# First group's attention: part of the head sums moved from the Vector engine to matmuls, with new PE and ACT schedules for the opening slots

A Trainium2 kernel in raw Bass, reviewed for correctness before it was run.

## The reference

~~~python
import numpy as np
import jax
import jax.numpy as jnp
def _softmax(x, axis=-1):
    return jax.nn.softmax(x, axis=axis)
def _gelu(x):
    return jax.nn.gelu(x, approximate=True)
def _silu(x):
    return jax.nn.silu(x)
def _sigmoid(x):
    return jax.nn.sigmoid(x)
def _layernorm(x, axis=-1, eps=1e-05):
    m = jnp.mean(x, axis=axis, keepdims=True)
    v = jnp.var(x, axis=axis, keepdims=True)
    return (x - m) / jnp.sqrt(v + eps)
def _scatter_add(tgt, idx, src, axis=0):
    return tgt.at[idx].add(src)
def _segment_sum(src, seg, n):
    return jax.ops.segment_sum(src, seg, n)
kernel_name = 'mk_flamingo_gated_d1_seqx_r4_f3299b'
def setup_inputs(seed: int=0):
    np.random.seed(seed)
    _w = jnp.asarray
    def _rec_inputs():
        import jax
        import jax.numpy as jnp
        _rk = jax.random.key(seed)
        x = -0.0003929 + 0.9999 * jax.random.normal(jax.random.fold_in(_rk, 1), (16, 256, 256), jnp.float32)
        _lenS = 256 - jax.random.randint(jax.random.fold_in(_rk, 7), (16,), 0, max(1, 256 // 4) + 1, jnp.int32)
        _lenS2 = 256 - jax.random.randint(jax.random.fold_in(_rk, 8), (16,), 0, max(1, 256 // 4) + 1, jnp.int32)
        _ctx_1024P = jax.random.normal(jax.random.fold_in(_rk, 11), (16, 16, 256), jnp.float32)
        _ctx_1024c = jax.random.dirichlet(jax.random.fold_in(_rk, 511), 0.3 * jnp.ones((16,), jnp.float32), (16, 256))
        _ctx_1024t = jnp.einsum('bsk,bkd->bsd', _ctx_1024c, _ctx_1024P)
        _ctx_1024t = _ctx_1024t * jax.lax.rsqrt(jnp.mean(jnp.square(_ctx_1024t)) + 1e-12) * 0.953939
        ctx_1024 = 2.81802e-05 + 1.00001 * (_ctx_1024t + 0.3 * jax.random.normal(jax.random.fold_in(_rk, 611), (16, 256, 256), jnp.float32))
        _g = jax.random.normal(jax.random.fold_in(_rk, 9001), (2, 1), jnp.float32)
        _g = jnp.sign(_g) * jnp.maximum(jnp.abs(_g), 1.0) + (_g == 0) * 1.0
        g_xattn = _g[0]
        g_ffn = _g[1]
        return (x, ctx_1024, g_xattn, g_ffn)
    x, ctx_1024, g_xattn, g_ffn = _rec_inputs()
    def _L0_xattn_setup():
        import jax, jax.numpy as jnp
        import numpy as np
        key = jax.random.key(seed)
        ks = jax.random.split(key, 6)
        B, S, D, H = (4, 1024, 256, 16)
        q = jax.random.normal(ks[0], (B, S, D), dtype=jnp.float32)
        encoder_output = jax.random.normal(ks[1], (B, S, D), dtype=jnp.float32)
        W_kv = jax.random.normal(ks[2], (2 * D, D), dtype=jnp.float32) * 0.02
        b_kv = jax.random.normal(ks[3], (2 * D,), dtype=jnp.float32) * 0.02
        W_out = jax.random.normal(ks[4], (D, D), dtype=jnp.float32) * 0.02
        b_out = jax.random.normal(ks[5], (D,), dtype=jnp.float32) * 0.02
        return {'q': q, 'encoder_output': encoder_output, 'W_kv': W_kv, 'b_kv': b_kv, 'W_out': W_out, 'b_out': b_out, 'heads': H}
    _L0_xattn_all = _L0_xattn_setup()
    _L0_xattn_in = {k: v for k, v in _L0_xattn_all.items() if k in ('W_kv', 'b_kv', 'W_out', 'b_out')}
    del _L0_xattn_all
    def _L0_ffn_setup():
        import jax, jax.numpy as jnp
        import numpy as np
        NUM_EXPERTS = 8
        EXPERT_CAPACITY = 2.0
        DIM = 256
        HIDDEN_DIM = 1024
        key = jax.random.key(seed)
        k_x, k_g, k_w1, k_w2 = jax.random.split(key, 4)
        n, t, d, f, e = (8, 256, DIM, HIDDEN_DIM, NUM_EXPERTS)
        x = jax.random.normal(k_x, (n, t, d), dtype=jnp.float32)
        gate_w = jax.random.normal(k_g, (e, d), dtype=jnp.float32) * 0.02
        w1 = jax.random.normal(k_w1, (e, d, f), dtype=jnp.float32) * 0.02
        w2 = jax.random.normal(k_w2, (e, f, d), dtype=jnp.float32) * 0.02
        return {'x': x, 'gate_w': gate_w, 'w1': w1, 'w2': w2}
    _L0_ffn_all = _L0_ffn_setup()
    _L0_ffn_in = {k: v for k, v in _L0_ffn_all.items() if k in ('gate_w', 'w1', 'w2')}
    del _L0_ffn_all
    return {'x': x, 'ctx_1024': ctx_1024, 'g_xattn': g_xattn, 'g_ffn': g_ffn, 'L0_xattn_W_kv': _L0_xattn_in['W_kv'], 'L0_xattn_b_kv': _L0_xattn_in['b_kv'], 'L0_xattn_W_out': _L0_xattn_in['W_out'], 'L0_xattn_b_out': _L0_xattn_in['b_out'], 'L0_ffn_gate_w': _L0_ffn_in['gate_w'], 'L0_ffn_w1': _L0_ffn_in['w1'], 'L0_ffn_w2': _L0_ffn_in['w2']}
def reference(x, ctx_1024, g_xattn, g_ffn, L0_xattn_W_kv, L0_xattn_b_kv, L0_xattn_W_out, L0_xattn_b_out, L0_ffn_gate_w, L0_ffn_w1, L0_ffn_w2):
    import jax
    import jax.numpy as jnp
    def _L0_xattn_ref(q, encoder_output, W_kv, b_kv, W_out, b_out, heads):
        import jax, jax.numpy as jnp
        import numpy as np
        B, S, D = q.shape
        d_k = D // heads
        kv = (encoder_output @ W_kv.T + b_kv).reshape(B, S, heads, d_k, 2)
        k = kv[..., 0]
        v = kv[..., 1]
        qh = q.reshape(B, S, heads, d_k)
        scale = jnp.sqrt(jnp.float32(d_k))
        scores = jnp.einsum('bshd,bstd->bsht', qh, k) / scale
        attn = jax.nn.softmax(scores, axis=-1)
        context = jnp.einsum('bsht,bstd->bshd', attn, v).reshape(B, S, D)
        return context @ W_out.T + b_out
    def _L0_ffn_ref(x, gate_w, w1, w2):
        import jax, jax.numpy as jnp
        import numpy as np
        NUM_EXPERTS = 8
        EXPERT_CAPACITY = 2.0
        DIM = 256
        HIDDEN_DIM = 1024
        n, t, d = x.shape
        e = gate_w.shape[0]
        k = int(EXPERT_CAPACITY * t / e)
        scores = jnp.einsum('ntd,ed->nte', x, gate_w)
        probs = jax.nn.softmax(scores, axis=-1)
        g, m = jax.lax.top_k(probs.transpose(0, 2, 1), k)
        batch_idx = jnp.arange(n)[:, None, None]
        xin = x[batch_idx, m]
        h = jnp.einsum('nekd,edf->nekf', xin, w1)
        h = jax.nn.gelu(h, approximate=False)
        h = jnp.einsum('nekf,efd->nekd', h, w2)
        out_tok = g[..., None] * h
        out = jnp.zeros((n, t, d), dtype=x.dtype).at[batch_idx, m].add(out_tok)
        return out
    x = x + jnp.tanh(g_xattn[0]) * _L0_xattn_ref(_layernorm(x, axis=-1), ctx_1024, L0_xattn_W_kv, L0_xattn_b_kv, L0_xattn_W_out, L0_xattn_b_out, 16)
    x = x + jnp.tanh(g_ffn[0]) * _L0_ffn_ref(_layernorm(x, axis=-1), L0_ffn_gate_w, L0_ffn_w1, L0_ffn_w2)
    return x
_drawn_inputs = setup_inputs
def setup_inputs(seed=0):
    import zlib
    import numpy as np
    out = dict(_drawn_inputs(seed))
    spreads = {}
    factors = {'ctx_1024': 2.744,
     'L0_xattn_W_kv': 2.747,
     'L0_xattn_b_kv': 8.0,
     'L0_xattn_W_out': 2.691,
     'L0_xattn_b_out': 3.543,
     'L0_ffn_gate_w': 3.43,
     'L0_ffn_w1': 3.051,
     'L0_ffn_w2': 2.97}
    for name, (base, spread) in spreads.items():
        noise = np.random.default_rng([zlib.crc32(name.encode()), seed]).standard_normal(out[name].shape)
        drawn = base * np.exp(spread * noise) if base else spread * noise
        out[name] = jnp.asarray(drawn.astype(out[name].dtype))
    for name, factor in factors.items():
        out[name] = (out[name] * factor).astype(out[name].dtype)
    return out
~~~

## The kernel before

This version passed the check below.

Parts that the change does not touch are left out, as marked.

~~~python
from contextlib import ExitStack
import concourse.bass as bass
from concourse import mybir
def flamingo_gated_block_kernel(nc, x, ctx_in, g_xattn, g_ffn, W_kv, b_kv, W_out, b_out, gate_w, w1, w2, out):
    fp32 = mybir.dt.float32
    bf16 = mybir.dt.bfloat16
    f32r = mybir.dt.float32r
    ALU = mybir.AluOpType
    ACT = mybir.ActivationFunctionType
    AX = mybir.AxisListType
    B, T, D = x.shape
    E, _, F = w1.shape
    P = 128
    H = 16
    DK = D // H
    CAP = 2 * T // E
    G = 4
    BG = B // G
    J = T // P
    TG = BG * J
    DC = D // P
    FC = F // P
    EP = E // 2
    HK, HC = 10, 11
    HP = H - min(HK, HC)
    BV = 2
    NR = TG + 2
    EPS = 1e-5
    assert 2 * CAP == P and TG == E and BG == 4
    x_t = x.rearrange("b (j p) c -> (b j) p c", p=P)
    c_t = ctx_in.rearrange("b (j p) c -> (b j) p c", p=P)
    o_t = out.rearrange("b (j p) c -> (b j) p c", p=P)
    x2_d = nc.dram_tensor("x2_scratch", [B * J, P, D], fp32).ap()
    Q = 4
    FQ = F // Q
    w1_q = w1.rearrange("e (c p) (q f) -> e q p c f", p=P, q=Q)
    w1x_d = nc.dram_tensor("w1_parts", [E * Q, P, 2, DC, FQ], fp32).ap()
    w2_d = w2.rearrange("e (f p) d -> e p f d", p=P)
    es = ExitStack()
    with es:
        def sb(name, shape, dt=fp32):
            return es.enter_context(nc.sbuf_tensor(name, shape, dt))
        def sb_overlaid(first, second):
            with nc.sbuf_tensor(*first) as one:
                pass
            return one, sb(*second)
        def sem(name):
            return es.enter_context(nc.semaphore(name))
# ... lines 49 to 76 left out
        S = sb("S", [P, H * DK])
# ... lines 78 to 108 left out
        xin = sb("xin", [P, 2, DC, E, BG, CAP], f32r)
        GT = sb("GT", [P, BG, EP, T])
        w1in, w1s = sb_overlaid(("w1in", [P, Q, 2, DC, FQ], fp32), ("w1s", [P, Q, 2, DC, FQ], f32r))
        w2l, w2s = sb_overlaid(("w2l", [P, 2, FC, D], f32r), ("w2s", [P, 2, FC, D], fp32))
        w2h = xnh
        hh = [xnl[:, :, :], hp1[:, 0:FC * BG * CAP].rearrange("p (f n) -> p f n", f=FC)]
        hl = Sel[:, :, :, :, :].rearrange("p (x y) j e s -> p x (y j e s)", x=2).rearrange("p x (f n) -> p x f n", f=FC)
        ys = sb("ys", [P, 2, 2, D])
        Y = sb("Y", [P, BG, EP, D])
        Gs = Y[:, :, :, :].rearrange("p b e t -> p b (e t)").rearrange("p b (j e s) -> p b j e s", j=J, e=E)
        w1raw = Y
        xr = sb("xr", [P, 4, D])
        bank = [es.enter_context(nc.psum_tensor(f"bank{i}", [P, 512], fp32)) for i in range(8)]
        KV, S0, S1, HB, YB = bank[0:2], bank[2], bank[3], bank[4:6], bank[6:8]
        XB = HB + [S1]
        CB = HB + YB
        rest_loaded = sem("rest_loaded")
        setup_loaded, setup_b, gates_loaded, gates_tanh = sem("setup_loaded"), sem("setup_b"), sem("gates_loaded"), sem("gates_tanh")
        ident_ready, consts_ready = sem("ident_ready"), sem("consts_ready")
        setup_t, setup_ev = sem("setup_t"), sem("setup_ev")
        bias_rows, bias_step, bias_moved = sem("bias_rows"), sem("bias_step"), sem("bias_moved")
        mv_set, grec_ready = sem("mv_set"), sem("grec_ready")
        x_loaded, c_loaded = sems("x_loaded", 4), sems("c_loaded", 2)
        ctT_psum, ctT_ready, kv_psum, kvs_ready = sem("ctT_psum"), sem("ctT_ready"), sem("kv_psum"), sem("kvs_ready")
# ... lines 133 to 143 left out
            sem("gstep"), sem("gexp_ready"), sem("pr_ready"), sem("prT_psum"), sem("work_ready"), sem("found8"),
            sem("removed8"), sem("mask_ready"), sem("cum_ready"), sem("posm_ready"))
        posT_psum, posT_ready, sel_ready = sem("posT_psum"), sem("posT_ready"), sem("sel_ready")
        w2h_ready, w2l_ready, hh_ready, hl_ready = sem("w2h_ready"), sem("w2l_ready"), sem("hh_ready"), sem("hl_ready")
        gs_ready, gsv_ready = sem("gs_ready"), sem("gsv_ready")
        gt_psum, gt_ready, xin_psum, xin_ready = sem("gt_psum"), sem("gt_ready"), sem("xin_psum"), sem("xin_ready")
        w1_loaded, w2_loaded = sems("w1_loaded", Q), sems("w2_loaded", 2)
        raw_loaded, high_made, low_psum, low_made, parts_stored = (
            sems("raw_loaded", Q), sem("high_made"), sem("low_psum"), sem("low_made"), sems("parts_stored", Q))
        minus_ready, w1_ready = sem("minus_ready"), sem("w1_ready")
        h_psum, h_ready, y_psum, y_ready = sem("h_psum"), sem("h_ready"), sem("y_psum"), sem("y_ready")
        y_moved = [sems("y_moved_even", 2), sems("y_moved_odd", 2)]
        comb_psum, fin_ready = sem("comb_psum"), sem("fin_ready")
        xr_loaded, out_stored = sems("xr_loaded", 4), sems("out_stored", 4)
        out_done = sem("out_done")
        block = es.enter_context(nc.Block())
        @block.sync
        def _(sp):
            def load_x(g, i):
# ... lines 163 to 166 left out
            def load_c(g, i):
# ... lines 168 to 170 left out
                sp.dma_start(ct[:, i % 2, :], c_t[bass.ds(t, 1)].rearrange("o p c -> p (o c)")).then_inc(c_loaded[i % 2], 16)
            def store_x2(g, i, known=False):
                t = g * TG + i
                if not known:
# ... lines 175 to 180 left out
            def load_raw(e, k):
                if e > 0:
                    sp.wait_ge(low_psum, Q * (e - 1) + k + 1)
                sp.dma_start(w1raw[:, k, 0:DC, :], w1_q[e, k]).then_inc(raw_loaded[k], 16)
            def store_parts(e, k):
                sp.wait_ge(low_made, Q * e + k + 1)
                sp.dma_start(w1x_d[Q * e + k], w1s[:, k].bitcast(fp32)).then_inc(parts_stored[k], 16)
            def load_w2(g, e):
                if not (isinstance(g, int) and g == 0 and e < 2):
# ... lines 190 to 207 left out
            def store_out(g, i):
                t = g * TG + i
                sp.wait_ge(fin_ready, t + 1)
                sp.dma_start(o_t[bass.ds(t, 1)].rearrange("o p c -> p (o c)"), xr[:, i % 4, :]).then_inc(out_stored[i] if i < 4 else out_done, 16)
            sp.dma_start(con[0:1, 0:D], b_kv.rearrange("(o a n) -> o a n", o=1, a=2)[:, 0, :]).then_inc(setup_b, 16)
            sp.dma_start(co[0:1, 0:D], b_kv.rearrange("(o a n) -> o a n", o=1, a=2)[:, 1, :]).then_inc(setup_b, 16)
            sp.dma_start(bias_row[0:1, 2 * D:3 * D], b_out.rearrange("(o n) -> o n", o=1)).then_inc(setup_b, 16)
            sp.dma_start(ct[:, 0, :], c_t[0]).then_inc(c_loaded[0], 16)
# ... lines 216 to 218 left out
            sp.dma_start(xt[:, 0, :], x_t[0]).then_inc(x_loaded[0], 16)
            sp.dma_start(gates[:, 0:1], g_xattn.rearrange("(a n) -> a n", a=1).broadcast_to([P, 1])).then_inc(gates_loaded, 16)
            sp.dma_start(gates[:, 1:2], g_ffn.rearrange("(a n) -> a n", a=1).broadcast_to([P, 1])).then_inc(gates_loaded, 16)
            load_x(0, 1)
# ... lines 223 to 282 left out
        def _(pool):
            def share(heads, in0, in1, dst, n_tree, done):
                full = [P, heads, DK, DK]
                in0, in1 = in0.unsqueeze(1).broadcast_to(full), in1.unsqueeze(2).broadcast_to(full)
                pv = prod_p[:, 0:heads * DK * DK].rearrange("p (h a b) -> p h a b", a=DK, b=DK)
                pool.tensor_tensor(pv, in0, in1, ALU.mult).then_inc(prodp_s, 1)
                pool.wait_ge(prodp_s, n_tree + 1)
                src = prod_p[:, 0:heads * DK * DK].rearrange("p (r b) -> p r b", b=DK)
# ... lines 291 to 293 left out
                    pool.tensor_tensor(nxt, src[:, :, 0:w], src[:, :, w:2 * w], ALU.add).then_inc(tree_s, 1)
                    pool.wait_ge(tree_s, 3 * n_tree + k + 1)
                    src = nxt
                pool.tensor_tensor(dst.rearrange("p (r b) -> p r b", b=1), src[:, :, 0:1], src[:, :, 1:2], ALU.add).then_inc(done, 1)
            def rsqrt(n):
                pool.wait_ge(ve_ready, n + 1)
                pool.tensor_tensor(rs[:, :], ve[:, :], neg_half[:, :], ALU.pow).then_inc(rs_ready, 1)
            def tile_of(g, i):
                t = g * TG + i
                qi = q[:, i % 2, :].rearrange("p (h d) -> p h d", d=DK)[:, HK:H, :]
                Kv = kvs[:, i % 2, 0:D].rearrange("p (t d) -> p t d", d=DK)
                Vv = kvs[:, i % 2, D:2 * D].rearrange("p (d t) -> p d t", t=DK)
                Ev = Ex[:, :].rearrange("p (h t) -> p h t", t=DK)[:, HC:H, :]
                pool.wait_ge(q_ready, t + 1)
                pool.wait_ge(kvs_ready, t + 1)
                if not (isinstance(g, int) and g == 0 and i == 0):
                    pool.wait_ge(Sc_ready, t)
                share(H - HK, Kv, qi, S[:, HK * DK:H * DK], 2 * t, Sp_done)
                rsqrt(NR * g + i + 1)
                pool.wait_ge(E_ready, t + 1)
                if not (isinstance(g, int) and g == 0 and i == 0):
                    pool.wait_ge(con_ready, t)
                share(H - HC, Vv, Ev, co[:, HC * DK:H * DK], 2 * t + 1, cop_done)
            def attention(g):
                for i in range(TG):
                    tile_of(g, i)
                rsqrt(NR * g + TG + 1)
            def gated_selection(g):
                for b in range(BG - BV):
                    pool.wait_ge(sel_ready, g * BG + b + 1)
                    for j in range(J):
                        ins = pool.tensor_tensor(Gs[:, b, j], Sel[:, b, j].bitcast(fp32), pr[:, j, b, :].unsqueeze(2).broadcast_to([P, E, CAP]), ALU.mult)
                    ins.then_inc(gs_ready, 1)
            pool.iota(iota1[:, :], pattern=[[1, CAP]], base=1, channel_multiplier=0,
                      allow_small_or_imprecise_dtypes=True).then_inc(consts_ready, 1)
            pool.memset(neg_half[:, :], -0.5).then_inc(consts_ready, 1)
            pool.memset(ident[:, :], 0.0).then_inc(ident_ready, 1)
            pool.wait_ge(ident_ready, 1)
            pool.affine_select(out=ident[:, :], in_=ident[:, :], compare_op=ALU.not_equal, fill=1.0,
                               base=0, pattern=[[-1, P]], channel_multiplier=1).then_inc(ident_ready, 1)
            pool.wait_ge(ident_ready, 2)
            pool.tensor_scalar(minus_ident[:, :], ident[:, :], -1.0, None, ALU.mult).then_inc(minus_ready, 1)
            pool.wait_ge(consts_ready, 2)
            rsqrt(0)
# ... lines 338 to 344 left out
        def _(dve):
            def first(g, i=0):
                return isinstance(g, int) and g == 0 and i == 0
            def wait_apart(sem, value):
                dve.wait_ge(sem, value)
                dve.memset(spare[:, :], 0.0)
            def products(heads, in0, in1, dst, n, done):
                full = [P, heads, DK, DK]
                in0, in1 = in0.unsqueeze(1).broadcast_to(full), in1.unsqueeze(2).broadcast_to(full)
                pv = prod_v[:, 0:heads * DK * DK].rearrange("p (h a b) -> p h a b", a=DK, b=DK)
                dve.tensor_tensor(pv, in0, in1, ALU.mult).then_inc(prodv_s, 1)
                dve.wait_ge(prodv_s, n + 1)
                dve.tensor_reduce(dst, prod_v[:, 0:heads * DK * DK].rearrange("p (r b) -> p r b", b=DK), axis=AX.X, op=ALU.add).then_inc(done, 1)
            def stats(g, i_x, i_x2):
                if i_x is not None:
                    t = g * TG + i_x
                    dve.wait_ge(x_loaded[i_x % 4], 16 * (g * (TG // 4) + i_x // 4) + 16)
                    dve.bn_stats(st1[:, :], xt[:, i_x % 4, :]).then_inc(st_x, 1)
                    wait_apart(st_x, t + 1)
                    dve.bn_aggr(mv[:, 0, :], st1[:, :]).then_inc(mv_ready, 1)
                if i_x2 is not None:
                    t = g * TG + i_x2
                    dve.wait_ge(x2_ready, t + 1)
# ... lines 368 to 373 left out
            def make_q(g, i):
                dve.tensor_scalar(q[:, i % 2, :], xt[:, i % 4, :], mv[:, 0, 0:1], rs[:, 0:1], ALU.subtract, ALU.mult).then_inc(q_ready, 1)
            def make_xn(g, i):
                if i == 0:
                    dve.wait_ge(xin_psum, 2 * DC * BG * g)
                dve.tensor_scalar(xn[:, i % 2, :], x2[:, i % 2, :], mv[:, 1, 0:1], rs[:, 1:2], ALU.subtract, ALU.mult).then_inc(xn_ready, 1)
            def split_xn(g, i):
                dve.wait_ge(xnh_ready, g * TG + i + 1)
                dve.tensor_tensor(xnl[:, i, :], xn[:, i % 2, :], xnh[:, i, :].bitcast(fp32), ALU.subtract).then_inc(xnl_ready, 1)
            def residual(g, i):
                t = g * TG + i
                dve.wait_ge(wo_psum, t + 1)
                if not (isinstance(g, int) and g == 0 and i < 2):
                    dve.wait_ge(x2_stored[i % 2], 16 * (g * (TG // 2) + i // 2))
                dve.scalar_tensor_tensor(x2[:, i % 2, :], S0[:, 0:D], tanh_g[:, 0:1], xt[:, i % 4, :],
                                         ALU.mult, ALU.add).then_inc(x2_ready, 1)
            def tile_of(g, i):
                t = g * TG + i
                kvp = KV[i % 2]
                Kp = kvp[:, 0:D].rearrange("p (t d) -> p t d", d=DK)
                Vp = kvp[:, D:2 * D].rearrange("p (d t) -> p d t", t=DK)
                qi = q[:, i % 2, :].rearrange("p (h d) -> p h d", d=DK)[:, 0:HK, :]
                Ev = Ex[:, :].rearrange("p (h t) -> p h t", t=DK)
                dve.wait_ge(kvs_ready, t + 1)
                dve.wait_ge(q_ready, t + 1)
                products(HK, Kp, qi, S[:, 0:HK * DK], 2 * t, Sv_done)
                if i > 0:
                    residual(g, i - 1)
                stats(g, i + 1 if i + 1 < TG else None, i - 1 if i > 0 else None)
                dve.wait_ge(Sp_done, t + 1)
                dve.wait_ge(Sv_done, t + 1)
                Sv = S[:, :].rearrange("p (h t) -> p h t", t=DK)
                dve.reduce_max(mx[:, :], Sv, AX.X).then_inc(mx_done, 1)
                dve.wait_ge(mx_done, t + 1)
                if not first(g, i):
                    dve.wait_ge(E_ready, t)
                dve.tensor_tensor(Sc[:, :].rearrange("p (h t) -> p h t", t=DK), Sv,
                                  mx[:, :].unsqueeze(2).broadcast_to([P, H, DK]), ALU.subtract).then_inc(Sc_ready, 1)
                dve.wait_ge(rs_ready, NR * g + i + 2)
                if i + 1 < TG:
                    if not (isinstance(g, int) and g == 0 and i == 0):
                        dve.wait_ge(cop_done, t)
                    make_q(g, i + 1)
                if i > 0:
                    make_xn(g, i - 1)
                dve.wait_ge(E_ready, t + 1)
                dve.tensor_reduce(den[:, :], Ev, axis=AX.X, op=ALU.add).then_inc(den_done, 1)
                products(HC, Vp, Ev[:, 0:HC, :], co[:, 0:HC * DK], 2 * t + 1, cov_done)
                if i > 0:
                    split_xn(g, i - 1)
                dve.wait_ge(den_done, t + 1)
                dve.reciprocal(rden[:, :], den[:, :]).then_inc(rden_done, 1)
                dve.wait_ge(rden_done, t + 1)
                dve.wait_ge(cop_done, t + 1)
                dve.wait_ge(cov_done, t + 1)
                if not first(g, i):
                    dve.wait_ge(coT_psum, t)
                dve.tensor_tensor(con[:, :].rearrange("p (h d) -> p h d", d=DK), co[:, :].rearrange("p (h d) -> p h d", d=DK),
                                  rden[:, :].unsqueeze(2).broadcast_to([P, H, DK]), ALU.mult).then_inc(con_ready, 1)
            def first_q(g):
                dve.wait_ge(rs_ready, NR * g + 1)
                make_q(g, 0)
            def end_attention(g):
                residual(g, TG - 1)
                stats(g, None, TG - 1)
# ... lines 439 to 441 left out
            def gate_softmax(g):
# ... lines 443 to 452 left out
                dve.wait_ge(grec_ready, g + 1)
                dve.tensor_tensor(v8(pr), v8(pe_), bc(grec), ALU.mult).then_inc(pr_ready, 1)
            sums_after = {4: 0, 6: 1}
            def choose_tokens(g, gl):
# ... lines 457 to 468 left out
                dve.wait_ge(mask_ready, g + 1)
                dve.tensor_tensor_scan(cum[:, :], ones_f[0:BG * E, :], mask[:, :], 0.0, ALU.mult, ALU.add).then_inc(cum_ready, 1)
                dve.wait_ge(cum_ready, g + 1)
                dve.tensor_tensor(posm[0:BG * E, :], cum[:, :], mask[:, :], ALU.mult).then_inc(posm_ready, 1)
                if gl is not None:
                    last_sum(gl, 2)
                    last_sum(gl, 3)
            def last_sum(g, i):
                dve.wait_ge(comb_psum, g * TG + i + 1)
                dve.wait_ge(xr_loaded[i % 4], 16 * (g * (TG // 4) + i // 4) + 16)
                dve.scalar_tensor_tensor(xr[:, i % 4, :], CB[i % 4][:, 0:D], tanh_g[:, 1:2], xr[:, i % 4, :],
                                         ALU.mult, ALU.add).then_inc(fin_ready, 1)
            def selection(g, gl):
                dve.wait_ge(posT_psum, g + 1)
# ... lines 483 to 485 left out
                for b in range(BG):
# ... lines 487 to 489 left out
                    for j in range(J):
                        ins = dve.tensor_tensor(Sel[:, b, j], iota1[:, :].unsqueeze(1).broadcast_to([P, E, CAP]),
                                                posT[:, j, b, :].unsqueeze(2).broadcast_to([P, E, CAP]), ALU.is_equal)
                    ins.then_inc(sel_ready, 1)
                if gl is not None:
                    last_sum(gl, 6)
# ... lines 496 to 569 left out
        def _(act):
            def copy(dst, src, done):
                act.activation(dst, src, ACT.Copy).then_inc(done, 1)
            def take_ctT(g, i):
                act.wait_ge(ctT_psum, g * TG + i + 1)
                copy(ctT[:, :, :].rearrange("p c t -> p (c t)"), S0[:, 0:D], ctT_ready)
            def take_kv(g, i):
                t = g * TG + i
                act.wait_ge(kv_psum, t + 1)
                if not (isinstance(g, int) and g == 0 and i < 2):
                    act.wait_ge(cop_done, t - 1)
                copy(kvs[:, i % 2, :], KV[i % 2][:, :], kvs_ready)
            def exponentials(g, i):
                t = g * TG + i
                act.wait_ge(Sc_ready, t + 1)
                if not (isinstance(g, int) and g == 0 and i == 0):
                    act.wait_ge(cov_done, t)
                    act.wait_ge(cop_done, t)
                act.activation(Ex[:, :], Sc[:, :], ACT.Exp, scale=DK ** -0.5).then_inc(E_ready, 1)
            def take_coT(g, i):
                act.wait_ge(coT_psum, g * TG + i + 1)
                copy(coT[:, :, :].rearrange("p c t -> p (c t)"), S1[:, 0:D], coT_ready)
            def round_xn(g, i):
                act.wait_ge(xn_ready, g * TG + i + 1)
                copy(xnh[:, i, :], xn[:, i % 2, :], xnh_ready)
            def take_xnT(g, i):
                act.wait_ge(xnT_psum, g * TG + i + 1)
                copy(xnT[:, :, :].rearrange("p c t -> p (c t)"), S1[:, 0:D], xnT_ready)
            def take_logits(g, i):
                act.wait_ge(lg_psum, g * TG + i + 1)
                copy(lg[:, i % J, i // J, :], S1[:, D:D + E], lg_ready)
            def gelu(g, e, k):
                act.wait_ge(h_psum, Q * (g * E + e) + k + 1)
                if e < 2 and k == 0:
                    act.wait_ge(gs_ready, (BG - BV) * (g + 1))
                    act.wait_ge(gsv_ready, BV * (g + 1))
                act.activation(hT[:, e % 2, 2 * k:2 * k + 2, :].rearrange("p f n -> p (f n)"), HB[k % 2][:, :], ACT.Gelu).then_inc(h_ready, 1)
            def take_y(g, e, pair):
                n = g * E + e
# ... lines 609 to 617 left out
            def type_w1(g, e, k):
                n = g * E + e
                act.wait_ge(w1_loaded[k], 16 * (n + 1))
                copy(w1s[:, k], w1in[:, k], w1_ready)
            def make_high(e, k):
                act.wait_ge(raw_loaded[k], 16 * (e + 1))
                if e > 0:
                    act.wait_ge(parts_stored[k], 16 * e)
                copy(w1s[:, k, 0], w1raw[:, k, 0:DC, :], high_made)
            def take_low(e, k):
                act.wait_ge(low_psum, Q * e + k + 1)
                copy(w1s[:, k, 1], CB[k][:, :].rearrange("p (c f) -> p c f", c=DC), low_made)
            def split_w1(e, ks):
                for k in ks:
                    make_high(e, k)
                for k in ks:
                    take_low(e, k)
            def take_GT(g, b):
                for j in range(J):
                    act.wait_ge(gt_psum, J * (g * BG + b) + j + 1)
                    copy(GT[:, b, :, P * j:P * (j + 1)], YB[j][:, :].rearrange("p (e t) -> p e t", e=EP), gt_ready)
            def begin_experts(g):
                for b in range(BG):
                    take_xin(g, b)
                    if b > 0 and not isinstance(g, int):
                        take_GT(g, b - 1)
# ... lines 644 to 647 left out
            def slots(ga, gf):
                for s in range(TG):
# ... lines 650 to 660 left out
                            take_GT(gf, BG - 1)
                        if s > 0:
                            type_w1(gf, s, 2)
                    if ga is not None and s > 0:
                        take_coT(ga, s - 1)
                    if ga is not None and s + 1 < TG:
                        take_kv(ga, s + 1)
                    if gf is not None and s > 0:
                        type_w1(gf, s, 3)
                    if gf is None:
                        split_w1(s, (0, 1))
                    if ga is not None and (gf is None or s > 0):
                        exponentials(ga, s)
                    if gf is None:
                        split_w1(s, (2, 3))
                    if ga is not None and s > 0:
                        round_xn(ga, s - 1)
                    if gf is not None and s > 0:
                        take_y(gf, s - 1, 0)
                    if gf is not None:
                        gelu(gf, s, 2)
                        gelu(gf, s, 3)
                        if ga is not None or s + 1 < E:
                            type_w1(gf, s + 1, 0)
                    if ga is not None and s > 0:
                        take_xnT(ga, s - 1)
                    if gf is not None and s > 0:
                        take_y(gf, s - 1, 1)
                    if ga is not None and s > 0:
                        take_logits(ga, s - 1)
                    if gf is not None and (ga is not None or s + 1 < E):
                        type_w1(gf, s + 1, 1)
                if ga is not None:
                    take_coT(ga, TG - 1)
                if gf is not None:
                    take_y(gf, E - 1, 0)
                if ga is not None:
                    round_xn(ga, TG - 1)
                    take_xnT(ga, TG - 1)
                    take_logits(ga, TG - 1)
                    gate_exp(ga)
                if gf is not None:
# ... lines 703 to 718 left out
                               src[:, D:2 * D].rearrange("p (t d) -> p t d", d=DK), ACT.Copy).then_inc(setup_ev, 1)
            for c in range(DC):
                act.wait_ge(setup_t, DC + c + 1)
                src = bank[5 + 2 * c]
                act.activation(woT[:, c, :], src[:, 0:D], ACT.Copy)
                act.activation(gwT[:, c, :], src[:, D:D + E], ACT.Copy).then_inc(setup_ev, 1)
            act.wait_ge(gates_loaded, 2 * 16)
            act.activation(tanh_g[:, :], gates[:, :], ACT.Tanh).then_inc(gates_tanh, 1)
            take_kv(0, 0)
            slots(0, None)
            for k in range(2):
                type_w1(0, 0, k)
            with act.Fori(0, G - 1) as g:
                first_loads(g + 1)
                take_ctT(g + 1, 0)
                take_kv(g + 1, 0)
                begin_experts(g)
                slots(g + 1, g)
            begin_experts(G - 1)
            slots(None, G - 1)
        @block.tensor
        def _(pe):
            def transposes(dst, src, n):
                for c in range(n):
                    ins = pe.transpose(dst[:, P * c:P * (c + 1)], src[:, P * c:P * (c + 1)], ident[:, :])
                return ins
            def ctx_transposes(g, i):
                t = g * TG + i
                pe.wait_ge(c_loaded[i % 2], 16 * (g * (TG // 2) + i // 2) + 16)
                if i == 0 and not isinstance(g, int):
                    pe.wait_ge(posT_ready, g)
                transposes(S0, ct[:, i % 2, :], DC).then_inc(ctT_psum, 1)
            def project_kv(g, i):
                t = g * TG + i
                pe.wait_ge(ctT_ready, t + 1)
                if not (isinstance(g, int) and g == 0 and i < 2):
                    pe.wait_ge(cov_done, t - 1)
                for c in range(DC):
                    pe.matmul(KV[i % 2][:, :], ctT[:, c, :], wkvT[:, c, :], start=(c == 0), stop=False)
                if isinstance(g, int) and i == 0:
                    pe.wait_ge(bias_moved, 3 * 16)
                pe.matmul(KV[i % 2][:, :], ones_b[:, :], bias_b[:, 0:2 * D], start=False, stop=True).then_inc(kv_psum, 1)
            def co_transposes(g, i):
                t = g * TG + i
                pe.wait_ge(con_ready, t + 1)
# ... lines 764 to 767 left out
                transposes(S1, con[:, :], DC).then_inc(coT_psum, 1)
            def project_out(g, i):
                pe.wait_ge(coT_ready, g * TG + i + 1)
                for c in range(DC):
                    pe.matmul(S0[:, 0:D], coT[:, c, :], woT[:, c, :], start=(c == 0), stop=False)
                pe.matmul(S0[:, 0:D], ones_b[:, :], bias_b[:, 2 * D:3 * D], start=False, stop=True).then_inc(wo_psum, 1)
            def xn_transposes(g, i):
                pe.wait_ge(xn_ready, g * TG + i + 1)
                transposes(S1, xn[:, i % 2, :], DC).then_inc(xnT_psum, 1)
            def logits(g, i):
                pe.wait_ge(xnT_ready, g * TG + i + 1)
                for c in range(DC):
                    ins = pe.matmul(S1[:, D:D + E], xnT[:, c, :], gwT[:, c, :], start=(c == 0), stop=(c == DC - 1))
                ins.then_inc(lg_psum, 1)
            def hidden(g, e, k):
                n = g * E + e
# ... lines 784 to 789 left out
                for f in range(2):
                    for m, (c, w, x_) in enumerate(terms):
                        ins = pe.matmul(HB[k % 2][:, D * f:D * (f + 1)], w1s[:, k, w, c, P * f:P * (f + 1)],
                                        xin[:, x_, c, e, :, :].rearrange("p b s -> p (b s)"), start=(m == 0), stop=(m == len(terms) - 1))
                ins.then_inc(h_psum, 1)
            def outputs(g, e, pair):
                n = g * E + e
# ... lines 797 to 807 left out
                for f in range(FC):
# ... lines 809 to 816 left out
                    ins = pe.matmul(YB[pair][:, 0:D], hl[:, e % 2, f, cols], w2h[:, f, :], start=False, stop=(f == FC - 1))
                ins.then_inc(y_psum, 1)
            def gather(g, b):
                n = g * BG + b
                pe.wait_ge(sel_ready, g * BG + max(b, 2) + 1)
                for m in range(2 * DC):
# ... lines 823 to 825 left out
                    for j in range(J):
                        ins = pe.matmul(XB[(2 * DC * b + m) % 3][:, :], part[:, J * b + j, P * c:P * (c + 1)],
                                        Sel[:, b, j, :, :].rearrange("p e s -> p (e s)"), start=(j == 0), stop=(j == J - 1))
                    ins.then_inc(xin_psum, 1)
            def gate_transposes(g, b):
                n = g * BG + b
# ... lines 832 to 837 left out
                for j in range(J):
                    if b > 0:
                        pe.wait_ge(gt_ready, J * (n - 1) + j + 1)
                    transposes(YB[j], Gs[:, b, j, :, :].rearrange("p e s -> p (e s)"), EP).then_inc(gt_psum, 1)
            def begin_experts(g):
                for b in range(BG):
# ... lines 844 to 846 left out
            def combine(g, i, pairs=range(EP)):
# ... lines 848 to 853 left out
                if i >= 4:
                    pe.wait_ge(fin_ready, TG * g + i - 3)
                for ep in pairs:
                    ins = pe.matmul(CB[i % 4][:, 0:D], GT[:, b, ep, P * j:P * (j + 1)], Y[:, b, ep, :],
                                    start=(ep == 0), stop=(ep == EP - 1))
                if ep == EP - 1:
                    ins.then_inc(comb_psum, 1)
            def low_part(e, k):
                pe.wait_ge(high_made, Q * e + k + 1)
                if e > 0:
                    pe.wait_ge(low_made, Q * (e - 1) + k + 1)
                pe.matmul(CB[k][:, :], ident[:, :], w1raw[:, k, 0:DC, :].rearrange("p c f -> p (c f)"), start=True, stop=False)
                pe.matmul(CB[k][:, :], minus_ident[:, :], w1s[:, k, 0].rearrange("p c f -> p (c f)"),
                          start=False, stop=True).then_inc(low_psum, 1)
            def begin_combine(g):
                for i in range(2):
                    combine(g, i, range(0, EP - 1))
                for i in range(2):
                    combine(g, i, range(EP - 1, EP))
            def slots(ga, gf):
                for s in range(TG):
                    if ga is not None and s + 1 < TG:
                        ctx_transposes(ga, s + 1)
                    if gf is not None:
                        hidden(gf, s, 0)
                        hidden(gf, s, 1)
                        if s == 0:
                            gate_transposes(gf, BG - 1)
                    if ga is not None and s > 0:
                        co_transposes(ga, s - 1)
                    if ga is not None and s + 1 < TG:
                        project_kv(ga, s + 1)
                    if ga is not None and s > 0:
                        project_out(ga, s - 1)
                    if gf is None:
                        for k in range(Q):
                            low_part(s, k)
                    if gf is not None and s > 0:
                        outputs(gf, s - 1, 0)
                    if gf is not None:
                        hidden(gf, s, 2)
                        hidden(gf, s, 3)
                    if ga is not None and s > 0:
                        xn_transposes(ga, s - 1)
                    if gf is not None and s > 0:
                        outputs(gf, s - 1, 1)
                    if ga is not None and s > 0:
                        logits(ga, s - 1)
            def end_attention(g, gf):
# ... lines 903 to 911 left out
                for j in range(J):
                    ins = pe.transpose(S1[0:BG * E, P * j:P * (j + 1)], pr[:, j, :, :].rearrange("p b e -> p (b e)"), ident[:, :])
                ins.then_inc(prT_psum, 1)
                if gf is not None:
                    begin_combine(gf)
# ... lines 917 to 922 left out
            def position_transposes(g):
                pe.wait_ge(posm_ready, g + 1)
                for j in range(J):
                    ins = pe.transpose(S0[:, P * j:P * (j + 1)], posm[:, P * j:P * (j + 1)], ident[:, :])
                ins.then_inc(posT_psum, 1)
            pe.wait_ge(ident_ready, 2)
            ctx_transposes(0, 0)
            pe.wait_ge(setup_loaded, 4 * 16)
            for c in range(DC):
                for a in range(4):
                    ins = pe.transpose(bank[4 + 2 * c][:, P * a:P * (a + 1)], wrow[:, a, P * c:P * (c + 1)], ident[:, :])
                ins.then_inc(setup_t, 1)
            pe.wait_ge(rest_loaded, 3 * 16)
            for c in range(DC):
                cols = slice(P * c, P * (c + 1))
                for a in range(2):
                    pe.transpose(bank[5 + 2 * c][:, P * a:P * (a + 1)], wrow[:, 4 + a, cols], ident[:, :])
                pe.transpose(bank[5 + 2 * c][:, D:D + E], gwrow[:, cols], ident[0:E, 0:E]).then_inc(setup_t, 1)
            pe.wait_ge(setup_ev, DC)
            project_kv(0, 0)
            pe.wait_ge(setup_ev, 2 * DC)
            pe.wait_ge(minus_ready, 1)
            slots(0, None)
            end_attention(0, None)
            with pe.Fori(0, G - 1) as g:
                ctx_transposes(g + 1, 0)
                project_kv(g + 1, 0)
                begin_experts(g)
                slots(g + 1, g)
                end_attention(g + 1, g)
            begin_experts(G - 1)
            slots(None, G - 1)
# ... lines 955 to 959 left out
_INS = ['x', 'ctx_1024', 'g_xattn', 'g_ffn', 'L0_xattn_W_kv', 'L0_xattn_b_kv', 'L0_xattn_W_out', 'L0_xattn_b_out',
        'L0_ffn_gate_w', 'L0_ffn_w1', 'L0_ffn_w2']
_OUTS = [((16, 256, 256), 'float32')]
def kernel(**inputs):
# ... lines 964 to 969 left out
    for name in _INS:
        a = _np.ascontiguousarray(inputs[name])
        arrays[f"in_{name}_dram"] = a
        args.append(nc.dram_tensor(f"in_{name}_dram", a.shape, _mybir.dt.from_np(a.dtype), kind="ExternalInput").ap())
    for i, (shape, dtype) in enumerate(_OUTS):
        dt = _mybir.dt.from_np(_np.dtype(dtype))
        args.append(nc.dram_tensor(f"out_{i}_dram", shape, dt, kind="ExternalOutput").ap())
# ... lines 977 to 981 left out
~~~

## The change

In the opening attention pass (group 0), the Vector engine carries most of the reduction work while TensorE has room. For eight heads the Vector engine now writes only the products, into the still unused `GT`. TensorE sums them with sixteen accumulating identity matmuls over strided slices, and ScalarE copies the sums into `S` and `co`. Splitting `w1` gives up two of its four PSUM banks for this, and PE and ACT get a dedicated `first_slots` order that interleaves attention, sums and the weight split.

~~~diff
--- before.py
+++ after.py
@@ -22,8 +22,9 @@
     FC = F // P
     EP = E // 2
     HK, HC = 10, 11
     HP = H - min(HK, HC)
+    HK0, HR = 11, 8
     BV = 2
     NR = TG + 2
     EPS = 1e-5
     assert 2 * CAP == P and TG == E and BG == 4
@@ -114,13 +115,15 @@
         hh = [xnl[:, :, :], hp1[:, 0:FC * BG * CAP].rearrange("p (f n) -> p f n", f=FC)]
         hl = Sel[:, :, :, :, :].rearrange("p (x y) j e s -> p x (y j e s)", x=2).rearrange("p x (f n) -> p x f n", f=FC)
         ys = sb("ys", [P, 2, 2, D])
         Y = sb("Y", [P, BG, EP, D])
+        prod_r = GT[:, :, :, :].rearrange("p b e t -> p (b e t)").rearrange("p (x n) -> p x n", x=2)
         Gs = Y[:, :, :, :].rearrange("p b e t -> p b (e t)").rearrange("p b (j e s) -> p b j e s", j=J, e=E)
         w1raw = Y
         xr = sb("xr", [P, 4, D])
         bank = [es.enter_context(nc.psum_tensor(f"bank{i}", [P, 512], fp32)) for i in range(8)]
         KV, S0, S1, HB, YB = bank[0:2], bank[2], bank[3], bank[4:6], bank[6:8]
+        LB, RB = HB, YB
         XB = HB + [S1]
         CB = HB + YB
         rest_loaded = sem("rest_loaded")
         setup_loaded, setup_b, gates_loaded, gates_tanh = sem("setup_loaded"), sem("setup_b"), sem("gates_loaded"), sem("gates_tanh")
@@ -149,8 +152,9 @@
         gt_psum, gt_ready, xin_psum, xin_ready = sem("gt_psum"), sem("gt_ready"), sem("xin_psum"), sem("xin_ready")
         w1_loaded, w2_loaded = sems("w1_loaded", Q), sems("w2_loaded", 2)
         raw_loaded, high_made, low_psum, low_made, parts_stored = (
             sems("raw_loaded", Q), sem("high_made"), sem("low_psum"), sem("low_made"), sems("parts_stored", Q))
+        red_prod, red_psum, red_ready = sem("red_prod"), sem("red_psum"), sem("red_ready")
         minus_ready, w1_ready = sem("minus_ready"), sem("w1_ready")
         h_psum, h_ready, y_psum, y_ready = sem("h_psum"), sem("h_ready"), sem("y_psum"), sem("y_ready")
         y_moved = [sems("y_moved_even", 2), sems("y_moved_odd", 2)]
         comb_psum, fin_ready = sem("comb_psum"), sem("fin_ready")
@@ -299,17 +303,18 @@
                 pool.wait_ge(ve_ready, n + 1)
                 pool.tensor_tensor(rs[:, :], ve[:, :], neg_half[:, :], ALU.pow).then_inc(rs_ready, 1)
             def tile_of(g, i):
                 t = g * TG + i
-                qi = q[:, i % 2, :].rearrange("p (h d) -> p h d", d=DK)[:, HK:H, :]
+                hk = HK0 if isinstance(g, int) else HK
+                qi = q[:, i % 2, :].rearrange("p (h d) -> p h d", d=DK)[:, hk:H, :]
                 Kv = kvs[:, i % 2, 0:D].rearrange("p (t d) -> p t d", d=DK)
                 Vv = kvs[:, i % 2, D:2 * D].rearrange("p (d t) -> p d t", t=DK)
                 Ev = Ex[:, :].rearrange("p (h t) -> p h t", t=DK)[:, HC:H, :]
                 pool.wait_ge(q_ready, t + 1)
                 pool.wait_ge(kvs_ready, t + 1)
                 if not (isinstance(g, int) and g == 0 and i == 0):
                     pool.wait_ge(Sc_ready, t)
-                share(H - HK, Kv, qi, S[:, HK * DK:H * DK], 2 * t, Sp_done)
+                share(H - hk, Kv, qi, S[:, hk * DK:H * DK], 2 * t, Sp_done)
                 rsqrt(NR * g + i + 1)
                 pool.wait_ge(E_ready, t + 1)
                 if not (isinstance(g, int) and g == 0 and i == 0):
                     pool.wait_ge(con_ready, t)
@@ -354,8 +359,12 @@
                 pv = prod_v[:, 0:heads * DK * DK].rearrange("p (h a b) -> p h a b", a=DK, b=DK)
                 dve.tensor_tensor(pv, in0, in1, ALU.mult).then_inc(prodv_s, 1)
                 dve.wait_ge(prodv_s, n + 1)
                 dve.tensor_reduce(dst, prod_v[:, 0:heads * DK * DK].rearrange("p (r b) -> p r b", b=DK), axis=AX.X, op=ALU.add).then_inc(done, 1)
+            def products_for_pe(in0, in1, x):
+                full = [P, HR, DK, DK]
+                dve.tensor_tensor(prod_r[:, x, :].rearrange("p (h a b) -> p h a b", a=DK, b=DK),
+                                  in0.unsqueeze(1).broadcast_to(full), in1.unsqueeze(2).broadcast_to(full), ALU.mult).then_inc(red_prod, 1)
             def stats(g, i_x, i_x2):
                 if i_x is not None:
                     t = g * TG + i_x
                     dve.wait_ge(x_loaded[i_x % 4], 16 * (g * (TG // 4) + i_x // 4) + 16)
@@ -391,18 +400,24 @@
                 t = g * TG + i
                 kvp = KV[i % 2]
                 Kp = kvp[:, 0:D].rearrange("p (t d) -> p t d", d=DK)
                 Vp = kvp[:, D:2 * D].rearrange("p (d t) -> p d t", t=DK)
-                qi = q[:, i % 2, :].rearrange("p (h d) -> p h d", d=DK)[:, 0:HK, :]
+                pe_sums = isinstance(g, int)
+                hk, h0 = (HK0, HR) if pe_sums else (HK, 0)
+                qi = q[:, i % 2, :].rearrange("p (h d) -> p h d", d=DK)
                 Ev = Ex[:, :].rearrange("p (h t) -> p h t", t=DK)
                 dve.wait_ge(kvs_ready, t + 1)
                 dve.wait_ge(q_ready, t + 1)
-                products(HK, Kp, qi, S[:, 0:HK * DK], 2 * t, Sv_done)
+                if pe_sums:
+                    products_for_pe(Kp, qi[:, 0:HR, :], 0)
+                products(hk - h0, Kp, qi[:, h0:hk, :], S[:, h0 * DK:hk * DK], 2 * t, Sv_done)
                 if i > 0:
                     residual(g, i - 1)
                 stats(g, i + 1 if i + 1 < TG else None, i - 1 if i > 0 else None)
                 dve.wait_ge(Sp_done, t + 1)
                 dve.wait_ge(Sv_done, t + 1)
+                if pe_sums:
+                    dve.wait_ge(red_ready, 2 * t + 1)
                 Sv = S[:, :].rearrange("p (h t) -> p h t", t=DK)
                 dve.reduce_max(mx[:, :], Sv, AX.X).then_inc(mx_done, 1)
                 dve.wait_ge(mx_done, t + 1)
                 if not first(g, i):
@@ -417,16 +432,20 @@
                 if i > 0:
                     make_xn(g, i - 1)
                 dve.wait_ge(E_ready, t + 1)
                 dve.tensor_reduce(den[:, :], Ev, axis=AX.X, op=ALU.add).then_inc(den_done, 1)
-                products(HC, Vp, Ev[:, 0:HC, :], co[:, 0:HC * DK], 2 * t + 1, cov_done)
+                if pe_sums:
+                    products_for_pe(Vp, Ev[:, 0:HR, :], 1)
+                products(HC - h0, Vp, Ev[:, h0:HC, :], co[:, h0 * DK:HC * DK], 2 * t + 1, cov_done)
                 if i > 0:
                     split_xn(g, i - 1)
                 dve.wait_ge(den_done, t + 1)
                 dve.reciprocal(rden[:, :], den[:, :]).then_inc(rden_done, 1)
                 dve.wait_ge(rden_done, t + 1)
                 dve.wait_ge(cop_done, t + 1)
                 dve.wait_ge(cov_done, t + 1)
+                if pe_sums:
+                    dve.wait_ge(red_ready, 2 * t + 2)
                 if not first(g, i):
                     dve.wait_ge(coT_psum, t)
                 dve.tensor_tensor(con[:, :].rearrange("p (h d) -> p h d", d=DK), co[:, :].rearrange("p (h d) -> p h d", d=DK),
                                   rden[:, :].unsqueeze(2).broadcast_to([P, H, DK]), ALU.mult).then_inc(con_ready, 1)
@@ -625,14 +644,36 @@
                     act.wait_ge(parts_stored[k], 16 * e)
                 copy(w1s[:, k, 0], w1raw[:, k, 0:DC, :], high_made)
             def take_low(e, k):
                 act.wait_ge(low_psum, Q * e + k + 1)
-                copy(w1s[:, k, 1], CB[k][:, :].rearrange("p (c f) -> p c f", c=DC), low_made)
-            def split_w1(e, ks):
-                for k in ks:
-                    make_high(e, k)
-                for k in ks:
-                    take_low(e, k)
+                copy(w1s[:, k, 1], LB[k % 2][:, :].rearrange("p (c f) -> p c f", c=DC), low_made)
+            def take_sums(i, x):
+                act.wait_ge(red_psum, 2 * i + x + 1)
+                copy((S, co)[x][:, 0:HR * DK], RB[x][:, 0:HR * DK], red_ready)
+            def first_slots():
+                for i in range(TG):
+                    if i > 0:
+                        take_coT(0, i - 1)
+                    if i + 1 < TG:
+                        take_ctT(0, i + 1)
+                    make_high(i, 0)
+                    make_high(i, 1)
+                    take_sums(i, 0)
+                    exponentials(0, i)
+                    if i + 1 < TG:
+                        take_kv(0, i + 1)
+                    take_low(i, 0)
+                    take_low(i, 1)
+                    if i > 0:
+                        round_xn(0, i - 1)
+                        take_xnT(0, i - 1)
+                    make_high(i, 2)
+                    make_high(i, 3)
+                    if i > 0:
+                        take_logits(0, i - 1)
+                    take_sums(i, 1)
+                    take_low(i, 2)
+                    take_low(i, 3)
             def take_GT(g, b):
                 for j in range(J):
                     act.wait_ge(gt_psum, J * (g * BG + b) + j + 1)
                     copy(GT[:, b, :, P * j:P * (j + 1)], YB[j][:, :].rearrange("p (e t) -> p e t", e=EP), gt_ready)
@@ -666,14 +707,10 @@
                     if ga is not None and s + 1 < TG:
                         take_kv(ga, s + 1)
                     if gf is not None and s > 0:
                         type_w1(gf, s, 3)
-                    if gf is None:
-                        split_w1(s, (0, 1))
-                    if ga is not None and (gf is None or s > 0):
+                    if ga is not None and s > 0:
                         exponentials(ga, s)
-                    if gf is None:
-                        split_w1(s, (2, 3))
                     if ga is not None and s > 0:
                         round_xn(ga, s - 1)
                     if gf is not None and s > 0:
                         take_y(gf, s - 1, 0)
@@ -689,8 +726,10 @@
                     if ga is not None and s > 0:
                         take_logits(ga, s - 1)
                     if gf is not None and (ga is not None or s + 1 < E):
                         type_w1(gf, s + 1, 1)
+                end_slots(ga, gf)
+            def end_slots(ga, gf):
                 if ga is not None:
                     take_coT(ga, TG - 1)
                 if gf is not None:
                     take_y(gf, E - 1, 0)
@@ -724,9 +763,10 @@
                 act.activation(gwT[:, c, :], src[:, D:D + E], ACT.Copy).then_inc(setup_ev, 1)
             act.wait_ge(gates_loaded, 2 * 16)
             act.activation(tanh_g[:, :], gates[:, :], ACT.Tanh).then_inc(gates_tanh, 1)
             take_kv(0, 0)
-            slots(0, None)
+            first_slots()
+            end_slots(0, None)
             for k in range(2):
                 type_w1(0, 0, k)
             with act.Fori(0, G - 1) as g:
                 first_loads(g + 1)
@@ -859,13 +899,38 @@
                 if ep == EP - 1:
                     ins.then_inc(comb_psum, 1)
             def low_part(e, k):
                 pe.wait_ge(high_made, Q * e + k + 1)
-                if e > 0:
-                    pe.wait_ge(low_made, Q * (e - 1) + k + 1)
-                pe.matmul(CB[k][:, :], ident[:, :], w1raw[:, k, 0:DC, :].rearrange("p c f -> p (c f)"), start=True, stop=False)
-                pe.matmul(CB[k][:, :], minus_ident[:, :], w1s[:, k, 0].rearrange("p c f -> p (c f)"),
+                if e > 0 or k > 1:
+                    pe.wait_ge(low_made, Q * e + k - 1)
+                pe.matmul(LB[k % 2][:, :], ident[:, :], w1raw[:, k, 0:DC, :].rearrange("p c f -> p (c f)"), start=True, stop=False)
+                pe.matmul(LB[k % 2][:, :], minus_ident[:, :], w1s[:, k, 0].rearrange("p c f -> p (c f)"),
                           start=False, stop=True).then_inc(low_psum, 1)
+            def sums(i, x):
+                pe.wait_ge(red_prod, 2 * i + x + 1)
+                for b in range(DK):
+                    ins = pe.matmul(RB[x][:, 0:HR * DK], ident[:, :], prod_r[:, x, :].rearrange("p (r b) -> p r b", b=DK)[:, :, b],
+                                    start=(b == 0), stop=(b == DK - 1))
+                ins.then_inc(red_psum, 1)
+            def first_slots():
+                for i in range(TG):
+                    if i > 0:
+                        co_transposes(0, i - 1)
+                    if i + 1 < TG:
+                        ctx_transposes(0, i + 1)
+                    if i > 0:
+                        project_out(0, i - 1)
+                    sums(i, 0)
+                    if i + 1 < TG:
+                        project_kv(0, i + 1)
+                    low_part(i, 0)
+                    low_part(i, 1)
+                    if i > 0:
+                        xn_transposes(0, i - 1)
+                        logits(0, i - 1)
+                    sums(i, 1)
+                    low_part(i, 2)
+                    low_part(i, 3)
             def begin_combine(g):
                 for i in range(2):
                     combine(g, i, range(0, EP - 1))
                 for i in range(2):
@@ -884,11 +949,8 @@
                     if ga is not None and s + 1 < TG:
                         project_kv(ga, s + 1)
                     if ga is not None and s > 0:
                         project_out(ga, s - 1)
-                    if gf is None:
-                        for k in range(Q):
-                            low_part(s, k)
                     if gf is not None and s > 0:
                         outputs(gf, s - 1, 0)
                     if gf is not None:
                         hidden(gf, s, 2)
@@ -941,9 +1003,9 @@
             pe.wait_ge(setup_ev, DC)
             project_kv(0, 0)
             pe.wait_ge(setup_ev, 2 * DC)
             pe.wait_ge(minus_ready, 1)
-            slots(0, None)
+            first_slots()
             end_attention(0, None)
             with pe.Fori(0, G - 1) as g:
                 ctx_transposes(g + 1, 0)
                 project_kv(g + 1, 0)
~~~

## The check

The check is the build for the chip, then a run in the instruction-level simulator with its race detector on. The run must end, and the outputs must be finite and agree with the reference within bounds. The ways it can end:

A. it passes
B. a data race: two accesses to the same memory (SBUF, PSUM or DRAM) that nothing orders, a PSUM bank conflict among them
C. a semaphore race: a wait that different increments can meet, or an increment or clear that is not ordered with a wait and can change what the wait sees
D. deadlock or hang: instructions wait on each other for ever, whether the build finds the cycle, the simulator stops, or the run times out
E. NaN or inf turns up in an output or on the way
F. wrong values: finite, but they differ from the reference by more than the check allows
G. a read of memory that was never written or still holds another tile's data, or an access out of bounds
H. the build refuses the kernel: no space, an operand or instruction that the hardware rules do not allow, or a check of the builder such as low-precision accumulation
I. the chip stops the program with an error

## The review, before the run

**PSUM S0, least trusted.** In `first_slots`, `S0[:, 0:D]` serves two purposes. `ctx_transposes` fills it for ACT's `take_ctT`, and `project_out` fills it for DVE's `residual`. Both use columns 0 to 255 on all partitions.

In the old `slots`, PE ran `ctx_transposes(s+1)`, `co_transposes(s-1)`, `project_kv(s+1)`, `project_out(s-1)`. The line `pe.wait_ge(ctT_ready, t + 1)` in `project_kv` therefore proved that ACT had read S0 before `project_out` overwrote it.

The new PE order is `co_transposes(0, i - 1)`, `ctx_transposes(0, i + 1)`, `project_out(0, i - 1)`, `sums(i, 0)`, and only then `project_kv(0, i + 1)`. The `ctT_ready` wait now comes after the overwrite.

The only wait between the transposes and the overwrite is `pe.wait_ge(coT_ready, g * TG + i + 1)`. ACT runs `take_coT(0, i - 1)` before `take_ctT(0, i + 1)`, so that wait is met before the S0 read begins.

Take i = 1. PE transposes context tile 2 into S0 and raises `ctT_psum` to 3. `project_out(0, 0)` needs only `coT_ready >= 1`, which ACT's preceding copy supplies. ACT then reads S0 for `take_ctT(0, 2)` while PE issues its `start=True` matmul into the same columns. `ctT_ready >= 3` is not awaited until `project_kv(0, 2)`.

No other wait closes this gap. `project_out` and `ctx_transposes` are shown in full, and the hidden lines of `co_transposes` run before the context transposes. The pattern repeats for i = 1 to 6. The Trainium skill's PSUM page says a TensorE write and a ScalarE read on one bank and quadrant are not arbitrated and collide.

**S0 in the other direction.** `ctx_transposes(i+1)` must follow DVE's `residual(i-2)`. The previous slot's `xn_transposes` waits `xn_ready`, which DVE raises after that residual. Safe.

**`prod_r` in GT.** The size is 2 × 2048 floats, exactly GT's 4096. DVE rewrites half x only after the previous tile's `red_ready` wait (`2 * t + 1` or `2 * t + 2`), which follows PE's reads. ACT's first `take_GT` waits `gt_psum`, which comes after the last `sums` in PE order. Safe.

**RB banks 6 and 7.** Half x is overwritten only after `red_prod` reaches 2i+x+1. DVE raises that after waiting for ACT's copy of tile i-1. Each bank holds one accumulation group at a time. Setup's use of banks 4 to 7 is closed by `pe.wait_ge(setup_ev, 2 * DC)`.

**LB banks 4 and 5.** Part n = 4e+k reuses the bank of part n-2, and the wait `low_made >= Q * e + k - 1` equals n-1. ACT makes the lows in order 0 to 3. Safe.

**S and co.** The heads split as ACT 0–7, DVE 8–10 and Pool 11–15. ACT's write follows DVE's `red_prod`, hence the previous tile's DVE reads. DVE awaits `red_ready` before `reduce_max` and before `con`. The bias staging in `co` keeps the order of the former DVE write, through the same chain.

**KV and Ex.** The extra product reads precede the reduction that raises `cov_done` on the same engine. Safe.

**Counts.** `red_prod`, `red_psum` and `red_ready` each rise twice per tile, 16 in all. Only group 0 has an integer `g` in `tile_of`, so every engine agrees on the mode.

**Deadlock.** Tiles 0 and 1 were followed through ACT, PE, DVE and Pool. ACT's first sums need `red_prod` 1, and that needs only `take_kv(0, 0)` and the first q. `make_high(1, k)` needs the tile-0 stores and reloads, which depend on lows already taken. The Sync order is partly hidden, so a small doubt remains.

**Shapes and numerics.** Each sum matmul has 128 fp32 columns with a step of 16 elements, and an identity product in fp32 is harmless. No SBUF is added.

Chances: A 4%, B 88%, C 1%, D 3%, E 0.5%, F 1.5%, G 0.5%, H 1%, I 0.5%.
Forecast: B

## The result

The version failed with a data race.

~~~text
PsumBankConflict: PSUM bank conflict (core 0): PE WRITE(bank2) and the earlier Activation READ(bank2) both use PSUM bank 2, partitions 0-31, and nothing orders them: the earlier instruction is Activation instruction #30 and engine PE is only synchronized with Activation instructions through #29. Two engines may not access one 2048-byte PSUM bank within the same 32-partition quadrant at the same time, reads included and whether or not their bytes overlap (here partitions 0-127 on Activation and 0-127 on PE): the bank is one single-ported RAM per partition and the hardware does not arbitrate. On trn2 the NEFF runs to completion and NRT reports TRAINIUM_NC_ERROR_TYPE_PSUM_COLLISION (NRT_EXEC_COMPLETED_WITH_ERR, code 1004), a colliding read can return corrupted data and a colliding Activation or DVE write is mostly dropped; measured for every pairing of a PE write, an Activation read or write and a DVE read or write in one block, clean across quadrants and across banks. Order the two with a semaphore wait, or put them on different banks. (neuron-cc's scheduler fences such pairs, in a pass concourse does not run; Tile serializes the accesses to each PSUM bank.)
Prior Instruction I-2845 : ACT Activation wait:S[ctT_psum]>=3 out=[dt.float32@ctT_set:[[256, 128], [1, 256]]] in=[dt.float32@bank2_set:[[512, 128], [1, 256]], 0, 1, 0] func=ActivationFunctionType.Copy  update:S[ctT_ready]++1
Current Instruction I-4116 :  PE Matmult wait:S[coT_ready]>=1 out=[dt.float32@bank2_set:[[512, 128], [1, 256]]] in=[dt.float32@woT_set:[[512, 128], [1, 256]], dt.float32@coT_set:[[256, 128], [1, 128]]] start_tensor_calc=True stop_tensor_calc=False tile_size=(128, 128) tile_position=(0, 0) 
~~~

## The repair

A later version passed the same check. Against the failing version:

~~~diff
--- before.py
+++ after.py
@@ -911,18 +911,19 @@
                     ins = pe.matmul(RB[x][:, 0:HR * DK], ident[:, :], prod_r[:, x, :].rearrange("p (r b) -> p r b", b=DK)[:, :, b],
                                     start=(b == 0), stop=(b == DK - 1))
                 ins.then_inc(red_psum, 1)
             def first_slots():
                 for i in range(TG):
                     if i > 0:
                         co_transposes(0, i - 1)
                     if i + 1 < TG:
                         ctx_transposes(0, i + 1)
+                        pe.wait_ge(ctT_ready, i + 2)
                     if i > 0:
                         project_out(0, i - 1)
                     sums(i, 0)
                     if i + 1 < TG:
                         project_kv(0, i + 1)
                     low_part(i, 0)
                     low_part(i, 1)
                     if i > 0:
                         xn_transposes(0, i - 1)
~~~

## Why

The fault is in the new `first_slots` orders on PE and ACT together with the single wait inside `project_out`. For a slot with i > 0 and i + 1 < TG, PE runs `co_transposes(0, i - 1)`, `ctx_transposes(0, i + 1)`, `project_out(0, i - 1)`, `sums(i, 0)` and then `project_kv(0, i + 1)`.

`ctx_transposes` writes the transposed context into `S0`, which is `bank[2]`. ACT's `take_ctT` copies `S0[:, 0:D]` out. `project_out` then starts a new accumulation in the same `S0[:, 0:D]`, and its only wait is `pe.wait_ge(coT_ready, g * TG + i + 1)`.

On ACT, the new `first_slots` runs `take_coT(0, i - 1)` directly before `take_ctT(0, i + 1)`. The increment that releases `project_out` therefore comes one ACT instruction before the read of `S0`.

Slot i = 1 matches the message by its semaphore values:

- The ACT instruction waits `ctT_psum` >= 3. That is `take_ctT(0, 2)`, since `g * TG + i + 1` is 3.
- The PE instruction waits `coT_ready` >= 1, writes bank2 and has `start_tensor_calc=True`. That is the c = 0 matmul of `project_out(0, 0)`.
- "engine PE is only synchronized with Activation instructions through #29" fits #29 being `take_coT(0, 0)`, and the unordered #30 is the `S0` copy.

The wait that would have ordered them, `pe.wait_ge(ctT_ready, t + 1)`, sits in `project_kv`. In the old `slots`, `project_kv(ga, s + 1)` stood before `project_out(ga, s - 1)`, so PE had already seen the copy finish. The new order moved it behind the overwrite. The same gap exists for i = 1 to 6. At i = 7 there is no further context tile, and `project_kv(0, 7)` in slot 6 already waited for the last copy.

The repair adds one line, `pe.wait_ge(ctT_ready, i + 2)`, straight after `ctx_transposes(0, i + 1)`. In slot 1 it waits for 3, the value that `take_ctT(0, 2)` raises. PE now reaches `project_out` only after ACT has finished reading the bank.

This is a cure: it orders the read before the overwrite, for bank and data alike. It makes no cycle, because both transposes that ACT needs are already issued on PE before the wait. The later `ctT_ready` wait in `project_kv` asks for the same value and becomes redundant in these slots. In slot 0 the new line is not needed for `project_out`, which does not run there.

The repair changes nothing else. The sums on TensorE, the banks `LB` and `RB`, `prod_r` in `GT` and the head split are unchanged in the version that passed. They were not the cause. The ACT order is unchanged too, but it is part of the cause: the race needs `take_coT` before `take_ctT` on ACT as well as the new PE order.

Two other cures follow from the code, both not run: moving `project_kv` back before `project_out`, or running ACT's `take_ctT` before `take_coT`, so that `coT_ready` covers both copies.

The message shows one pair only. That slots 2 to 6 had the same fault is read from the code. Whether the two accesses overlapped in simulated time, and which outputs would have come out wrong, is not settled.

## On a chip

Yes, if the two accesses overlap in time. The Trainium skill's PSUM page says a TensorE write and a ScalarE read on one bank and quadrant are not arbitrated, raise `PSUM_COLLISION` (status 1004) and can give the reader wrong data; the tool message says the same. By the code, a late ACT copy would also read output-projection sums in place of the transposed context, so that tile's keys and values would be wrong; no chip run is shown.

## The review in hindsight

The review was right, and it named the exact pair that the tool reported: `take_ctT(0, 2)` against `project_out(0, 0)` on `S0`, with `ctT_psum` 3 and `coT_ready` 1.

The step that decided it was comparing old and new PE order for a bank with two uses. It asked which wait used to prove that ACT had read `S0`, found it in `project_kv`, and saw that `project_kv` now comes after the overwrite. It then checked whether the one remaining wait, on `coT_ready`, could stand in. The ACT order showed that this increment comes before the read.

Its safe findings on `prod_r`, `RB`, `LB`, `S`, `co` and the counts agree with the repair, which left all of them unchanged and passed.

## What to carry to other kernels

When a change reorders calls on one engine, list for each PSUM bank with more than one use which wait proved the previous reader had finished, and check that the wait still stands before the next overwrite. The wait may live inside a helper written for another purpose, as `ctT_ready` did inside `project_kv`. Of the reading engine's own instructions, a semaphore from that engine covers at most those up to the one that carries the increment, so an increment one instruction before the read does not order the read before the overwrite.
